# A change to a kernel

A Trainium2 kernel in Tile for eight cores. Each change is traced through the code before it is run; then its result is given, and at the end why.

## The inputs

From the reference program:

~~~python
kernel_name = 'mk_decoder_postln_d1_seqx_r4_0f1b91'
~~~

The reference program's inputs, by name, type and shape, before any split over the cores:

~~~text
x: bfloat16 [16, 256, 512]
ctx_2048: bfloat16 [16, 256, 512]
L0_attn_Wq: bfloat16 [512, 2048]
L0_attn_bq: bfloat16 [2048]
L0_attn_Wk: bfloat16 [512, 512]
L0_attn_bk: bfloat16 [512]
L0_attn_Wv: bfloat16 [512, 512]
L0_attn_bv: bfloat16 [512]
L0_attn_Wo: bfloat16 [2048, 512]
L0_attn_bo: bfloat16 [512]
L0_xattn_w: bfloat16 [512]
L0_xattn_u: bfloat16 [512]
L0_ffn_W: bfloat16 [512, 512]
L0_ffn_bias: bfloat16 [512]
L0_ffn_rw1: bfloat16 [64, 512]
L0_ffn_rb1: bfloat16 [64]
L0_ffn_rw2: bfloat16 [32, 64]
L0_ffn_rb2: bfloat16 [32]
L0_ffn_A: bfloat16 [16, 16, 512]
L0_ffn_B: bfloat16 [16, 512, 16]
L0_ffn_gates: bfloat16 [16]
~~~

## The kernel

This version passes the check below.

~~~python
import numpy as np
import ml_dtypes
import concourse.bass as bass
from concourse import mybir
from concourse.kernels.custom_comms.mesh import tile_mesh_allgather_device
BF = mybir.dt.bfloat16
F = mybir.dt.float32
U32 = mybir.dt.uint32
A = mybir.ActivationFunctionType
OP = mybir.AluOpType
RG = [list(range(8))]
SH = ("core_a", "core_b", "hbm")
H, HKV, D, G = 16, 4, 128, 4
SCALE = 0.25
EPS = 1e-5
def input_shard_spec():
    return {"x": (SH, None, None), "ctx_2048": (SH, None, None)}
def _consts():
    d = np.arange(128)
    eye = np.eye(128)
    rot = np.zeros((128, 128))
    rot[d[0::2], d[1::2]] = -1.0
    rot[d[1::2], d[0::2]] = 1.0
    theta = 1.0 / 10000.0 ** (np.arange(0, 128, 2, dtype=np.float64) / 128)
    ang = np.arange(256)[None, :] * np.repeat(theta, 2)[:, None]
    e0 = np.zeros((128, 128))
    e0[0, :] = 1.0
    iota = np.broadcast_to(np.repeat(np.arange(16), 16)[None, :], (128, 256))
    return np.concatenate([eye, rot, rot.T, e0, np.cos(ang), np.sin(ang), iota], axis=1).astype(ml_dtypes.bfloat16)
def kernel(tc, ins, outs):
    nc = tc.nc
    V, S, T, P, SY = nc.vector, nc.scalar, nc.tensor, nc.gpsimd, nc.sync
    with tc.sbuf_pool(name="cst", bufs=1) as cs, tc.sbuf_pool(name="wk", bufs=2) as wk, \
            tc.sbuf_pool(name="act", bufs=3) as ac, \
            tc.psum_pool(name="mm", bufs=4) as pm, tc.psum_pool(name="po", bufs=1) as po, \
            tc.psum_pool(name="tp", bufs=2) as tpp:
        S.preload_act_table_set("natural_log_exp_and_others")
        cst = cs.tile([128, 1280], BF, name="cst")
        xT = cs.tile([128, 4, 512], BF, tag="sC", name="xT")
        SY.dma_start_transpose(out=xT[:], in_=ins["x"][:].flatten_outer_dims())
        wk_s = cs.tile([128, 4, 512], BF, tag="sA", name="wk_s")
        SY.dma_start(out=wk_s[:], in_=ins["L0_attn_Wk"][:].rearrange("(n p) c -> p n c", p=128))
        SY.dma_start(out=cst[:], in_=nc.inline_tensor(_consts(), name="tables")[:])
        vec = cs.tile([32, 128], BF, name="vec")
        V.memset(vec[:], 0.0)
        S.dma_start(out=vec[0:16, :], in_=ins["L0_attn_bq"][:].rearrange("(h d) -> h d", d=128))
        S.dma_start(out=vec[16:20, :], in_=ins["L0_attn_bk"][:].rearrange("(h d) -> h d", d=128))
        S.dma_start(out=vec[20:24, :], in_=ins["L0_xattn_w"][:].rearrange("(h d) -> h d", d=128))
        S.dma_start(out=vec[24:28, :], in_=ins["L0_xattn_u"][:].rearrange("(h d) -> h d", d=128))
        S.dma_start(out=vec[28:29, 0:64], in_=ins["L0_ffn_rb1"][:].unsqueeze(0))
        wv_s = cs.tile([128, 4, 512], BF, tag="sB", name="wv_s")
        SY.dma_start(out=wv_s[:], in_=ins["L0_attn_Wv"][:].rearrange("(n p) c -> p n c", p=128))
        rowb = cs.tile([128, 3, 512], BF, name="rowb")
        V.memset(rowb[:], 0.0)
        for i, n in enumerate(("L0_attn_bv", "L0_attn_bo", "L0_ffn_bias")):
            S.dma_start(out=rowb[0:1, i, :], in_=ins[n][:].unsqueeze(0))
        wq_s = cs.tile([128, 4, 4, 512], BF, tag="bA", name="wq_s")
        for g in range(4):
            SY.dma_start(out=wq_s[:, g], in_=ins["L0_attn_Wq"][:, g * 512:(g + 1) * 512].rearrange("(n p) c -> p n c", p=128))
        xn = cs.tile([128, 4, 512], BF, name="xn")
        SY.dma_start(out=xn[:], in_=ins["x"][:].flatten_outer_dims().rearrange("(n p) c -> p n c", p=128))
        wo_s = cs.tile([128, 16, 512], BF, tag="bB", name="wo_s")
        for q in range(2):
            SY.dma_start(out=wo_s[:, q * 8:(q + 1) * 8, :], in_=ins["L0_attn_Wo"][q * 1024:(q + 1) * 1024, :].rearrange("(n p) c -> p n c", p=128))
        vT = cs.tile([128, 4, 512], BF, name="vT")
        SY.dma_start_transpose(out=vT[:], in_=ins["ctx_2048"][:].flatten_outer_dims())
        wT = cs.tile([128, 4, 512], BF, name="wT")
        SY.dma_start_transpose(out=wT[:], in_=ins["L0_ffn_W"][:])
        aT = cs.tile([128, 4, 256], BF, name="aT")
        SY.dma_start_transpose(out=aT[:], in_=ins["L0_ffn_A"][:].flatten_outer_dims())
        r1T = cs.tile([128, 4, 64], BF, name="r1T")
        SY.dma_start_transpose(out=r1T[:], in_=ins["L0_ffn_rw1"][:])
        bsb = cs.tile([128, 16, 4, 16], BF, name="bsb")
        SY.dma_start(out=bsb[:], in_=ins["L0_ffn_B"][:].rearrange("e (p j) r -> p e j r", j=4))
        rw2 = cs.tile([32, 64], BF, name="rw2")
        SY.dma_start(out=rw2[:], in_=ins["L0_ffn_rw2"][:])
        rg = cs.tile([128, 2, 16], BF, name="rg")
        SY.dma_start(out=rg[64:65, 0, :], in_=ins["L0_ffn_rb2"][0:16].unsqueeze(0))
        SY.dma_start(out=rg[64:65, 1, :], in_=ins["L0_ffn_gates"][:].unsqueeze(0))
        eye, rot, rotT, e0 = (cst[:, i * 128:(i + 1) * 128] for i in range(4))
        cosb = cst[:, 512:768].unsqueeze(1).to_broadcast([128, 2, 256])
        sinb = cst[:, 768:1024].unsqueeze(1).to_broadcast([128, 2, 256])
        iota = cst[:, 1024:1280]
        def mm(shape=(128, 512), dt=F):
            return pm.tile(list(shape), dt, tag="mm", name="mm")
        epst = cs.tile([128, 1], F, name="epst")
        V.memset(epst[:], EPS)
        vp = tpp.tile([128, 32], BF, tag="tp", name="vp")
        T.transpose(vp[:], vec[:], eye[0:32, 0:32])
        vc = cs.tile([128, 32], F, name="vc")
        V.tensor_copy(out=vc[:], in_=vp[:])
        cn = cs.tile([128, 4], F, name="cn")
        V.tensor_tensor(out=cn[:], in0=vc[:, 20:24], in1=vc[:, 24:28], op=OP.add)
        V.tensor_scalar(out=cn[:], in0=cn[:], scalar1=-1.0, scalar2=None, op0=OP.mult)
        kr = cs.tile([128, 4, 512], BF, name="kr")
        krr = cs.tile([128, 4, 512], BF, name="krr")
        for j in range(4):
            p = mm()
            for c in range(4):
                T.matmul(p[:], lhsT=wk_s[:, c, j * 128:(j + 1) * 128], rhs=xT[:, c, :], start=(c == 0), stop=(c == 3))
            kb = wk.tile([128, 2, 256], BF, tag="kb", name="kb")
            S.activation(out=kb[:], in_=p[:].rearrange("p (b t) -> p b t", b=2), func=A.Identity, bias=vc[:, 16 + j:17 + j])
            kc = wk.tile([128, 2, 256], BF, tag="kc", name="kc")
            ks = wk.tile([128, 2, 256], BF, tag="ks", name="ks")
            V.tensor_tensor(out=kc[:], in0=kb[:], in1=cosb, op=OP.mult)
            V.tensor_tensor(out=ks[:], in0=kb[:], in1=sinb, op=OP.mult)
            p1 = mm()
            T.matmul(p1[:], lhsT=eye, rhs=kc[:].rearrange("p b t -> p (b t)"), start=True, stop=False)
            T.matmul(p1[:], lhsT=rotT, rhs=ks[:].rearrange("p b t -> p (b t)"), start=False, stop=True)
            V.tensor_copy(out=kr[:, j, :], in_=p1[:])
            p2 = mm()
            T.matmul(p2[:], lhsT=rot, rhs=kc[:].rearrange("p b t -> p (b t)"), start=True, stop=False)
            T.matmul(p2[:], lhsT=eye, rhs=ks[:].rearrange("p b t -> p (b t)"), start=False, stop=True)
            S.activation(out=krr[:, j, :], in_=p2[:], func=A.Copy)
        va = cs.tile([128, 4, 4, 130], BF, name="va")
        V.memset(va[:, :, :, 128:130], 1.0)
        for tt in range(4):
            p = mm()
            for c in range(4):
                T.matmul(p[:], lhsT=xT[:, c, tt * 128:(tt + 1) * 128], rhs=wv_s[:, c, :], start=(c == 0), stop=False)
            T.matmul(p[:], lhsT=e0, rhs=rowb[:, 0, :], start=False, stop=True)
            S.activation(out=va[:, tt, :, 0:128], in_=p[:].rearrange("p (j d) -> p j d", j=4), func=A.Copy)
        bp = cs.tile([128, 2, 128, 4], BF, name="bp")
        def prep_ffn():
            for hf in range(2):
                tp = tpp.tile([128, 4, 128], BF, tag="tp", name="tpB")
                for o4 in range(4):
                    src = wk.tile([128, 128], BF, tag="bsrc", name="bsrc")
                    P.tensor_copy(out=src[:].rearrange("p (e r) -> p e r", r=16), in_=bsb[:, hf * 8:(hf + 1) * 8, o4, :])
                    T.transpose(tp[:, o4, :], src[:], eye)
                V.tensor_copy(out=bp[:, hf].rearrange("p a j -> p j a"), in_=tp[:])
            tp = tpp.tile([64, 32], BF, tag="tp", name="tpR")
            T.transpose(tp[:], rw2[:], eye[0:32, 0:32])
            V.memset(r2[64:128, :], 0.0)
            V.tensor_copy(out=r2[0:64, :], in_=tp[:, 0:16])
            V.tensor_tensor(out=r2[64:65, :], in0=rg[64:65, 0, :], in1=rg[64:65, 1, :], op=OP.add)
            for k in range(2):
                V.memset(hs[k][64:128, :], 0.0)
                V.memset(hs[k][64:65, :], 1.0)
        r2 = cs.tile([128, 16], BF, name="r2")
        hs = [cs.tile([128, 128], BF, name=f"hs{k}") for k in range(2)]
        qc = cs.tile([128, 4, 4, 2, 256], BF, name="qc")
        qs = cs.tile([128, 4, 4, 2, 256], BF, name="qs")
        def qproj(j):
            for g in range(4):
                h = g * 4 + j
                p = mm()
                for c in range(4):
                    T.matmul(p[:], lhsT=wq_s[:, g, c, j * 128:(j + 1) * 128], rhs=xT[:, c, :], start=(c == 0), stop=(c == 3))
                qb = ac.tile([128, 2, 256], BF, tag="qb", name="qb")
                S.activation(out=qb[:], in_=p[:].rearrange("p (b t) -> p b t", b=2), func=A.Identity, bias=vc[:, h:h + 1])
                V.tensor_tensor(out=qc[:, j, g], in0=qb[:], in1=cosb, op=OP.mult)
                V.tensor_tensor(out=qs[:, j, g], in0=qb[:], in1=sinb, op=OP.mult)
        on = [cs.tile([128, 4, 4, 128], BF, name=f"on{tt}") for tt in range(4)]
        lsum = cs.tile([128, 4, 16], F, name="lsum")
        def attn(b, j):
            P0 = ac.tile([128, 4, 256], BF, tag="P0", name="P0", bufs=2)
            P1 = ac.tile([128, 4, 128], BF, tag="P1", name="P1", bufs=2)
            for st, gs in ((0, 0), (0, 2), (1, 0)):
                p = mm()
                if st == 0:
                    rc, rs = qc[:, j, gs:gs + 2, b, :], qs[:, j, gs:gs + 2, b, :]
                    dst = P0[:, gs:gs + 2, :]
                    pv = p[:].rearrange("p (g t) -> p g t", g=2)
                else:
                    rc, rs = qc[:, j, :, b, 128:256], qs[:, j, :, b, 128:256]
                    dst = P1[:]
                    pv = p[:].rearrange("p (g t) -> p g t", g=4)
                s0 = b * 256 + st * 128
                T.matmul(pv, lhsT=kr[:, j, s0:s0 + 128], rhs=rc, start=True, stop=False)
                T.matmul(pv, lhsT=krr[:, j, s0:s0 + 128], rhs=rs, start=False, stop=True)
                S.activation(out=dst, in_=pv, func=A.Exp, scale=SCALE)
                if st == 1:
                    P.affine_select(out=P1[:], in_=P1[:], pattern=[[0, 4], [1, 128]], compare_op=OP.is_ge, fill=0.0, base=0, channel_multiplier=-1)
                elif gs == 2:
                    P.affine_select(out=P0[:, :, 0:128], in_=P0[:, :, 0:128], pattern=[[0, 4], [1, 128]], compare_op=OP.is_ge, fill=0.0, base=0, channel_multiplier=-1)
            for th in (1, 0):
                tt = b * 2 + th
                o = po.tile([128, 4, 256], F, tag="o", name="o")
                for g in range(4):
                    if th == 0:
                        T.matmul(o[:, g, 0:129], lhsT=P0[:, g, 0:128], rhs=va[:, b * 2, j, 0:129], start=True, stop=True)
                    else:
                        T.matmul(o[:, g, 0:129], lhsT=P0[:, g, 128:256], rhs=va[:, b * 2, j, 0:129], start=True, stop=False)
                        T.matmul(o[:, g, 0:129], lhsT=P1[:, g, :], rhs=va[:, b * 2 + 1, j, 0:129], start=False, stop=True)
                rl = ac.tile([128, 4], F, tag="rl", name="rl")
                V.reciprocal(rl[:], o[:, :, 128])
                V.tensor_tensor(out=on[tt][:, :, j, :], in0=o[:, :, 0:128], in1=rl[:].unsqueeze(2).to_broadcast([128, 4, 128]), op=OP.mult)
        def ln(ps, out):
            st = wk.tile([128, 6], F, tag="st", name="st")
            mv = wk.tile([128, 2], F, tag="mv", name="mv")
            V.bn_stats(out=st[:], in_=ps)
            V.bn_aggr(out=mv[:], in_=st[:])
            lv = wk.tile([128, 1], F, tag="lv", name="lv")
            S.activation(out=lv[:], in_=mv[:, 1:2], func=A.Ln, bias=epst[:])
            rs = wk.tile([128, 1], F, tag="rs", name="rs")
            S.activation(out=rs[:], in_=lv[:], func=A.Exp, scale=-0.5)
            nm = wk.tile([128, 1], F, tag="nm", name="nm")
            V.scalar_tensor_tensor(out=nm[:], in0=mv[:, 0:1], scalar=-1.0, in1=rs[:], op0=OP.mult, op1=OP.mult)
            S.activation(out=out, in_=ps, func=A.Identity, scale=rs[:], bias=nm[:])
        x1a = cs.tile([128, 4, 512], BF, tag="sA", name="x1a")
        x1 = [x1a[:, tt, :] for tt in range(4)]
        x1Ta = cs.tile([128, 4, 4, 128], BF, tag="sC", name="x1Ta")
        x1T = [x1Ta[:, tt] for tt in range(4)]
        def attn_out(tt):
            oT = wk.tile([128, 16, 128], BF, tag="oT", name="oT")
            for q in range(2):
                tp = tpp.tile([128, 8, 128], BF, tag="tp", name="tpo")
                for i in range(8):
                    h = q * 8 + i
                    T.transpose(tp[:, i, :], on[tt][:, h // 4, h % 4, :], eye)
                if q == 0:
                    V.tensor_copy(out=oT[:, 0:8, :], in_=tp[:])
                else:
                    S.activation(out=oT[:, 8:16, :], in_=tp[:], func=A.Copy)
            p = mm()
            T.matmul(p[:], lhsT=eye, rhs=xn[:, tt, :], start=True, stop=False)
            T.matmul(p[:], lhsT=e0, rhs=rowb[:, 1, :], start=False, stop=False)
            for h in range(16):
                T.matmul(p[:], lhsT=oT[:, h, :], rhs=wo_s[:, h, :], start=False, stop=(h == 15))
            ln(p[:], x1[tt][:])
            tp = tpp.tile([128, 4, 128], BF, tag="tp", name="tpx")
            for c in range(4):
                T.transpose(tp[:, c, :], x1[tt][:, c * 128:(c + 1) * 128], eye)
            V.tensor_copy(out=x1T[tt][:], in_=tp[:])
        prev = {}
        x2a = cs.tile([128, 4, 512], BF, tag="sB", name="x2a")
        x2 = [x2a[:, tt, :] for tt in range(4)]
        x2T = [cs.tile([128, 4, 128], BF, name=f"x2T_{tt}") for tt in range(4)]
        def wkv(tt):
            b, th = tt // 2, tt % 2
            lo = 0
            o_ = wk.tile([128, 4, 129], F, tag="ob", name="ob")
            p_ = wk.tile([128, 4, 129], F, tag="pb", name="pb")
            q_ = wk.tile([128, 4, 129], F, tag="qbs", name="qbs")
            for t_, init, pv in zip((o_, p_, q_), (-1e38, 0.0, 0.0), prev.get(b, (None,) * 3)):
                if th == 0:
                    V.memset(t_[:, :, 0:1], init)
                else:
                    V.tensor_copy(out=t_[:, :, 0:1], in_=pv[:, :, 128:129])
            prev[b] = (o_, p_, q_)
            k = x1T[tt]
            v = vT[:, :, tt * 128:(tt + 1) * 128]
            for c in range(4):
                V.tensor_tensor_scan(out=o_[:, c, lo + 1:lo + 129], data0=k[:, c, :], data1=vc[:, 20 + c:21 + c].to_broadcast([128, 128]),
                                     initial=o_[:, c, lo:lo + 1], op0=OP.max, op1=OP.add)
            dl = wk.tile([128, 4, 128], F, tag="dl", name="dl")
            P.tensor_tensor(out=dl[:], in0=k[:], in1=o_[:, :, lo:lo + 128], op=OP.subtract)
            dx = wk.tile([128, 4, 128], F, tag="dx", name="dx")
            V.tensor_scalar(out=dx[:], in0=dl[:], scalar1=0.0, scalar2=None, op0=OP.max)
            e2 = wk.tile([128, 4, 128], BF, tag="e2", name="e2")
            a2 = dx
            ff = wk.tile([128, 4, 128], F, tag="ff", name="ff")
            S.activation(out=a2[:], in_=dx[:], func=A.Exp, scale=-1.0)
            for c in range(4):
                S.activation(out=ff[:, c, :], in_=dl[:, c, :], func=A.Exp, scale=-1.0, bias=cn[:, c:c + 1])
            V.tensor_scalar(out=dl[:], in0=dl[:], scalar1=0.0, scalar2=None, op0=OP.min)
            S.activation(out=e2[:], in_=dl[:], func=A.Exp)
            ev = wk.tile([128, 4, 128], BF, tag="ev", name="ev")
            V.tensor_tensor(out=ev[:], in0=e2[:], in1=v, op=OP.mult)
            for c in range(4):
                V.tensor_tensor_scan(out=q_[:, c, lo + 1:lo + 129], data0=a2[:, c, :], data1=e2[:, c, :],
                                     initial=q_[:, c, lo:lo + 1], op0=OP.mult, op1=OP.add)
            for c in range(4):
                V.tensor_tensor_scan(out=p_[:, c, lo + 1:lo + 129], data0=a2[:, c, :], data1=ev[:, c, :],
                                     initial=p_[:, c, lo:lo + 1], op0=OP.mult, op1=OP.add)
            t2 = wk.tile([128, 4, 128], F, tag="t2", name="t2")
            V.scalar_tensor_tensor(out=t2[:], in0=ff[:], scalar=1e13, in1=q_[:, :, lo:lo + 128], op0=OP.min, op1=OP.mult)
            lt = wk.tile([128, 4, 128], F, tag="lt", name="lt")
            S.activation(out=lt[:], in_=t2[:], func=A.Ln, bias=1.0)
            rc = lt
            S.activation(out=rc[:], in_=lt[:], func=A.Exp, scale=-1.0)
            t1 = ff
            V.scalar_tensor_tensor(out=t1[:], in0=ff[:], scalar=1e13, in1=p_[:, :, lo:lo + 128], op0=OP.min, op1=OP.mult)
            nu = t1
            P.tensor_tensor(out=nu[:], in0=t1[:], in1=v, op=OP.add)
            y = wk.tile([128, 4, 128], BF, tag="y", name="y")
            V.tensor_tensor(out=y[:], in0=nu[:], in1=rc[:], op=OP.mult)
            p = mm()
            T.matmul(p[:], lhsT=eye, rhs=x1[tt][:], start=True, stop=False)
            for c in range(4):
                T.matmul(p[:, c * 128:(c + 1) * 128], lhsT=y[:, c, :], rhs=eye, start=False, stop=(c == 3))
            ln(p[:], x2[tt][:])
            tp = tpp.tile([128, 4, 128], BF, tag="tp", name="tpy")
            for c in range(4):
                T.transpose(tp[:, c, :], x2[tt][:, c * 128:(c + 1) * 128], eye)
            V.tensor_copy(out=x2T[tt][:], in_=tp[:])
        o_dram = outs[0][:].rearrange("(r b) (h q) c -> b h q r c", b=2, h=2)
        evs = [None]
        def ffn(tt):
            xk = x2T[tt]
            ph = mm((64, 128))
            for c in range(4):
                T.matmul(ph[:], lhsT=r1T[:, c, :], rhs=xk[:, c, :], start=(c == 0), stop=(c == 3))
            pb_ = mm()
            for c in range(4):
                T.matmul(pb_[:], lhsT=xk[:, c, :], rhs=wT[:, c, :], start=(c == 0), stop=False)
            T.matmul(pb_[:], lhsT=eye, rhs=x2[tt][:], start=False, stop=False)
            T.matmul(pb_[:], lhsT=e0, rhs=rowb[:, 2, :], start=False, stop=False)
            pa = mm((128, 2, 128))
            for hf in range(2):
                for c in range(4):
                    T.matmul(pa[:, hf, :], lhsT=aT[:, c, hf * 128:(hf + 1) * 128], rhs=xk[:, c, :], start=(c == 0), stop=(c == 3))
            xa = wk.tile([128, 2, 128], BF, tag="xa", name="xa")
            S.activation(out=xa[:], in_=pa[:], func=A.Copy)
            hb = wk.tile([64, 128], F, tag="hb", name="hb")
            V.tensor_scalar(out=hb[:], in0=ph[:], scalar1=vc[0:64, 28:29], scalar2=None, op0=OP.add)
            hm = wk.tile([64, 128], F, tag="hm", name="hm")
            V.tensor_scalar(out=hm[:], in0=hb[:], scalar1=-40.0, scalar2=None, op0=OP.max)
            S.activation(out=hm[:], in_=hm[:], func=A.Exp, scale=-1.0)
            S.activation(out=hm[:], in_=hm[:], func=A.Ln, bias=1.0)
            S.activation(out=hm[:], in_=hm[:], func=A.Exp, scale=-1.0)
            hv = hs[tt % 2]
            V.tensor_tensor(out=hv[0:64, :], in0=hb[:], in1=hm[:], op=OP.mult)
            pl = mm((128, 16))
            T.matmul(pl[:], lhsT=hv[:], rhs=r2[:], start=True, stop=True)
            lg = wk.tile([128, 16], F, tag="lg", name="lg")
            V.tensor_copy(out=lg[:], in_=pl[:])
            m8 = wk.tile([128, 8], F, tag="m8", name="m8")
            i8 = wk.tile([128, 8], U32, tag="i8", name="i8")
            V.max(out=m8[:], in_=lg[:])
            V.max_index(out=i8[:], in_max=m8[:], in_values=lg[:])
            fi = wk.tile([128, 2], F, tag="fi", name="fi")
            V.tensor_copy(out=fi[:], in_=i8[:, 0:2])
            sw = wk.tile([128, 4], F, tag="sw", name="sw")
            V.tensor_tensor(out=sw[:, 2:3], in0=m8[:, 1:2], in1=m8[:, 0:1], op=OP.subtract)
            S.activation(out=sw[:, 3:4], in_=sw[:, 2:3], func=A.Exp)
            V.tensor_scalar(out=sw[:, 2:3], in0=sw[:, 3:4], scalar1=1.0, scalar2=None, op0=OP.add)
            V.reciprocal(sw[:, 0:1], sw[:, 2:3])
            V.tensor_tensor(out=sw[:, 1:2], in0=sw[:, 0:1], in1=sw[:, 3:4], op=OP.mult)
            c0 = wk.tile([128, 256], BF, tag="c0", name="c0")
            c1 = wk.tile([128, 256], BF, tag="c1", name="c1")
            V.tensor_scalar(out=c0[:], in0=iota, scalar1=fi[:, 0:1], scalar2=sw[:, 0:1], op0=OP.is_equal, op1=OP.mult)
            V.tensor_scalar(out=c1[:], in0=iota, scalar1=fi[:, 1:2], scalar2=sw[:, 1:2], op0=OP.is_equal, op1=OP.mult)
            pc = mm((128, 2, 128))
            for hf in range(2):
                T.matmul(pc[:, hf, :], lhsT=c0[:, hf * 128:(hf + 1) * 128], rhs=eye, start=True, stop=False)
                T.matmul(pc[:, hf, :], lhsT=c1[:, hf * 128:(hf + 1) * 128], rhs=eye, start=False, stop=True)
            wx = wk.tile([128, 2, 128], BF, tag="wx", name="wx")
            V.tensor_tensor(out=wx[:], in0=xa[:], in1=pc[:], op=OP.mult)
            for hf in range(2):
                T.matmul(pb_[:], lhsT=wx[:, hf, :], rhs=bp[:, hf].rearrange("p a j -> p (a j)"), start=False, stop=(hf == 1))
            mine = cs.tile([128, 512], BF, name=f"mine{tt}")
            if tt % 2 == 0:
                evs[0] = cs.tile([128, 2, 8, 512], BF, tag="bA" if tt == 0 else "bB", name=f"every{tt}")
            every = evs[0][:, tt % 2]
            ln(pb_[:], mine[:])
            tile_mesh_allgather_device(tc, every, mine[:], "R p f -> S p R f", replica_groups=RG)
            SY.dma_start(out=o_dram[tt // 2, tt % 2], in_=every)
        for j in range(4):
            qproj(j)
            attn(0, j)
        prep_ffn()
        attn_out(0)
        attn(1, 0)
        attn_out(1)
        wkv(0)
        attn(1, 1)
        attn(1, 2)
        wkv(1)
        attn(1, 3)
        ffn(0)
        attn_out(2)
        ffn(1)
        attn_out(3)
        wkv(2)
        ffn(2)
        wkv(3)
        ffn(3)
~~~

## The check

Each version is built for the chip and then run in the instruction-level simulator with its race detector on. The run must end, and the outputs must be finite and agree with the reference within bounds. A version can fail by a data race, a semaphore race, a deadlock, NaN or inf, wrong values, a read of memory that it has not written, or a refusal by the build. The simulator fills memory that was never written with NaN and refuses most reads of bytes that still belong to an earlier tile. Tile gives a tile its slot at its first write; tiles of one tag take their slots in the order in which the code first writes them, while other ready work may be reordered; a deadlock over slots is found when the kernel is built.

## Change 1, to the kernel above

~~~diff
--- before.py
+++ after.py
@@ -23,45 +23,47 @@
     rot[d[1::2], d[0::2]] = 1.0
     theta = 1.0 / 10000.0 ** (np.arange(0, 128, 2, dtype=np.float64) / 128)
     ang = np.arange(256)[None, :] * np.repeat(theta, 2)[:, None]
+    sgn = np.where(d % 2 == 0, -1.0, 1.0)[:, None]
     e0 = np.zeros((128, 128))
     e0[0, :] = 1.0
     iota = np.broadcast_to(np.repeat(np.arange(16), 16)[None, :], (128, 256))
-    return np.concatenate([eye, rot, rot.T, e0, np.cos(ang), np.sin(ang), iota], axis=1).astype(ml_dtypes.bfloat16)
+    return np.concatenate([eye, rot.T, e0, np.cos(ang), np.sin(ang), sgn * np.sin(ang), iota],
+                          axis=1).astype(ml_dtypes.bfloat16)
 def kernel(tc, ins, outs):
     nc = tc.nc
     V, S, T, P, SY = nc.vector, nc.scalar, nc.tensor, nc.gpsimd, nc.sync
     with tc.sbuf_pool(name="cst", bufs=1) as cs, tc.sbuf_pool(name="wk", bufs=2) as wk, \
             tc.sbuf_pool(name="act", bufs=3) as ac, \
-            tc.psum_pool(name="mm", bufs=4) as pm, tc.psum_pool(name="po", bufs=1) as po, \
+            tc.psum_pool(name="mm", bufs=3) as pm, tc.psum_pool(name="po", bufs=3) as po, \
             tc.psum_pool(name="tp", bufs=2) as tpp:
         S.preload_act_table_set("natural_log_exp_and_others")
-        cst = cs.tile([128, 1280], BF, name="cst")
+        cst = cs.tile([128, 1408], BF, name="cst")
         xT = cs.tile([128, 4, 512], BF, tag="sC", name="xT")
         SY.dma_start_transpose(out=xT[:], in_=ins["x"][:].flatten_outer_dims())
         wk_s = cs.tile([128, 4, 512], BF, tag="sA", name="wk_s")
         SY.dma_start(out=wk_s[:], in_=ins["L0_attn_Wk"][:].rearrange("(n p) c -> p n c", p=128))
-        SY.dma_start(out=cst[:], in_=nc.inline_tensor(_consts(), name="tables")[:])
         vec = cs.tile([32, 128], BF, name="vec")
         V.memset(vec[:], 0.0)
         S.dma_start(out=vec[0:16, :], in_=ins["L0_attn_bq"][:].rearrange("(h d) -> h d", d=128))
         S.dma_start(out=vec[16:20, :], in_=ins["L0_attn_bk"][:].rearrange("(h d) -> h d", d=128))
+        SY.dma_start(out=cst[:], in_=nc.inline_tensor(_consts(), name="tables")[:])
         S.dma_start(out=vec[20:24, :], in_=ins["L0_xattn_w"][:].rearrange("(h d) -> h d", d=128))
         S.dma_start(out=vec[24:28, :], in_=ins["L0_xattn_u"][:].rearrange("(h d) -> h d", d=128))
         S.dma_start(out=vec[28:29, 0:64], in_=ins["L0_ffn_rb1"][:].unsqueeze(0))
         wv_s = cs.tile([128, 4, 512], BF, tag="sB", name="wv_s")
         SY.dma_start(out=wv_s[:], in_=ins["L0_attn_Wv"][:].rearrange("(n p) c -> p n c", p=128))
         rowb = cs.tile([128, 3, 512], BF, name="rowb")
-        V.memset(rowb[:], 0.0)
+        P.memset(rowb[:], 0.0)
         for i, n in enumerate(("L0_attn_bv", "L0_attn_bo", "L0_ffn_bias")):
             S.dma_start(out=rowb[0:1, i, :], in_=ins[n][:].unsqueeze(0))
         wq_s = cs.tile([128, 4, 4, 512], BF, tag="bA", name="wq_s")
         for g in range(4):
             SY.dma_start(out=wq_s[:, g], in_=ins["L0_attn_Wq"][:, g * 512:(g + 1) * 512].rearrange("(n p) c -> p n c", p=128))
-        xn = cs.tile([128, 4, 512], BF, name="xn")
-        SY.dma_start(out=xn[:], in_=ins["x"][:].flatten_outer_dims().rearrange("(n p) c -> p n c", p=128))
         wo_s = cs.tile([128, 16, 512], BF, tag="bB", name="wo_s")
         for q in range(2):
             SY.dma_start(out=wo_s[:, q * 8:(q + 1) * 8, :], in_=ins["L0_attn_Wo"][q * 1024:(q + 1) * 1024, :].rearrange("(n p) c -> p n c", p=128))
+        xn = cs.tile([128, 4, 512], BF, name="xn")
+        SY.dma_start(out=xn[:], in_=ins["x"][:].flatten_outer_dims().rearrange("(n p) c -> p n c", p=128))
         vT = cs.tile([128, 4, 512], BF, name="vT")
         SY.dma_start_transpose(out=vT[:], in_=ins["ctx_2048"][:].flatten_outer_dims())
         wT = cs.tile([128, 4, 512], BF, name="wT")
@@ -77,10 +79,11 @@
         rg = cs.tile([128, 2, 16], BF, name="rg")
         SY.dma_start(out=rg[64:65, 0, :], in_=ins["L0_ffn_rb2"][0:16].unsqueeze(0))
         SY.dma_start(out=rg[64:65, 1, :], in_=ins["L0_ffn_gates"][:].unsqueeze(0))
-        eye, rot, rotT, e0 = (cst[:, i * 128:(i + 1) * 128] for i in range(4))
-        cosb = cst[:, 512:768].unsqueeze(1).to_broadcast([128, 2, 256])
-        sinb = cst[:, 768:1024].unsqueeze(1).to_broadcast([128, 2, 256])
-        iota = cst[:, 1024:1280]
+        eye, rotT, e0 = (cst[:, i * 128:(i + 1) * 128] for i in range(3))
+        cosb, sinb, sgnb = (cst[:, 384 + 256 * i:640 + 256 * i] for i in range(3))
+        iota = cst[:, 1152:1408]
+        def rep(tab, n):
+            return tab.unsqueeze(1).to_broadcast([128, n, 256])
         def mm(shape=(128, 512), dt=F):
             return pm.tile(list(shape), dt, tag="mm", name="mm")
         epst = cs.tile([128, 1], F, name="epst")
@@ -93,34 +96,35 @@
         V.tensor_tensor(out=cn[:], in0=vc[:, 20:24], in1=vc[:, 24:28], op=OP.add)
         V.tensor_scalar(out=cn[:], in0=cn[:], scalar1=-1.0, scalar2=None, op0=OP.mult)
         kr = cs.tile([128, 4, 512], BF, name="kr")
-        krr = cs.tile([128, 4, 512], BF, name="krr")
-        for j in range(4):
+        kcs = {}
+        def kproj(j):
             p = mm()
             for c in range(4):
                 T.matmul(p[:], lhsT=wk_s[:, c, j * 128:(j + 1) * 128], rhs=xT[:, c, :], start=(c == 0), stop=(c == 3))
-            kb = wk.tile([128, 2, 256], BF, tag="kb", name="kb")
+            kb = ac.tile([128, 2, 256], BF, tag="kb", name="kb", bufs=2)
             S.activation(out=kb[:], in_=p[:].rearrange("p (b t) -> p b t", b=2), func=A.Identity, bias=vc[:, 16 + j:17 + j])
-            kc = wk.tile([128, 2, 256], BF, tag="kc", name="kc")
-            ks = wk.tile([128, 2, 256], BF, tag="ks", name="ks")
-            V.tensor_tensor(out=kc[:], in0=kb[:], in1=cosb, op=OP.mult)
-            V.tensor_tensor(out=ks[:], in0=kb[:], in1=sinb, op=OP.mult)
+            kc = ac.tile([128, 2, 256], BF, tag="kc", name="kc", bufs=3)
+            ks = ac.tile([128, 2, 256], BF, tag="ks", name="ks", bufs=3)
+            V.tensor_tensor(out=kc[:], in0=kb[:], in1=rep(cosb, 2), op=OP.mult)
+            V.tensor_tensor(out=ks[:], in0=kb[:], in1=rep(sinb, 2), op=OP.mult)
+            kcs[j] = kc, ks
+        def krope(j):
+            kc, ks = kcs[j]
             p1 = mm()
             T.matmul(p1[:], lhsT=eye, rhs=kc[:].rearrange("p b t -> p (b t)"), start=True, stop=False)
             T.matmul(p1[:], lhsT=rotT, rhs=ks[:].rearrange("p b t -> p (b t)"), start=False, stop=True)
             V.tensor_copy(out=kr[:, j, :], in_=p1[:])
-            p2 = mm()
-            T.matmul(p2[:], lhsT=rot, rhs=kc[:].rearrange("p b t -> p (b t)"), start=True, stop=False)
-            T.matmul(p2[:], lhsT=eye, rhs=ks[:].rearrange("p b t -> p (b t)"), start=False, stop=True)
-            S.activation(out=krr[:, j, :], in_=p2[:], func=A.Copy)
         va = cs.tile([128, 4, 4, 130], BF, name="va")
-        V.memset(va[:, :, :, 128:130], 1.0)
-        for tt in range(4):
+        P.memset(va[:, :, :, 128:130], 1.0)
+        def vproj(tt):
             p = mm()
             for c in range(4):
                 T.matmul(p[:], lhsT=xT[:, c, tt * 128:(tt + 1) * 128], rhs=wv_s[:, c, :], start=(c == 0), stop=False)
             T.matmul(p[:], lhsT=e0, rhs=rowb[:, 0, :], start=False, stop=True)
             S.activation(out=va[:, tt, :, 0:128], in_=p[:].rearrange("p (j d) -> p j d", j=4), func=A.Copy)
         bp = cs.tile([128, 2, 128, 4], BF, name="bp")
+        r2 = cs.tile([128, 16], BF, name="r2")
+        hs = [cs.tile([128, 128], BF, name=f"hs{k}") for k in range(2)]
         def prep_ffn():
             for hf in range(2):
                 tp = tpp.tile([128, 4, 128], BF, tag="tp", name="tpB")
@@ -131,62 +135,61 @@
                 V.tensor_copy(out=bp[:, hf].rearrange("p a j -> p j a"), in_=tp[:])
             tp = tpp.tile([64, 32], BF, tag="tp", name="tpR")
             T.transpose(tp[:], rw2[:], eye[0:32, 0:32])
-            V.memset(r2[64:128, :], 0.0)
+            P.memset(r2[64:128, :], 0.0)
             V.tensor_copy(out=r2[0:64, :], in_=tp[:, 0:16])
             V.tensor_tensor(out=r2[64:65, :], in0=rg[64:65, 0, :], in1=rg[64:65, 1, :], op=OP.add)
             for k in range(2):
-                V.memset(hs[k][64:128, :], 0.0)
-                V.memset(hs[k][64:65, :], 1.0)
-        r2 = cs.tile([128, 16], BF, name="r2")
-        hs = [cs.tile([128, 128], BF, name=f"hs{k}") for k in range(2)]
-        qc = cs.tile([128, 4, 4, 2, 256], BF, name="qc")
-        qs = cs.tile([128, 4, 4, 2, 256], BF, name="qs")
-        def qproj(j):
-            for g in range(4):
-                h = g * 4 + j
-                p = mm()
-                for c in range(4):
-                    T.matmul(p[:], lhsT=wq_s[:, g, c, j * 128:(j + 1) * 128], rhs=xT[:, c, :], start=(c == 0), stop=(c == 3))
-                qb = ac.tile([128, 2, 256], BF, tag="qb", name="qb")
-                S.activation(out=qb[:], in_=p[:].rearrange("p (b t) -> p b t", b=2), func=A.Identity, bias=vc[:, h:h + 1])
-                V.tensor_tensor(out=qc[:, j, g], in0=qb[:], in1=cosb, op=OP.mult)
-                V.tensor_tensor(out=qs[:, j, g], in0=qb[:], in1=sinb, op=OP.mult)
+                P.memset(hs[k][64:128, :], 0.0)
+                P.memset(hs[k][64:65, :], 1.0)
+        qr = [cs.tile([128, 4, 4, 256], BF, name=f"qr{b}") for b in range(2)]
+        def qproj(b, g):
+            qb = ac.tile([128, 4, 256], BF, tag="qb", name="qb")
+            qw = ac.tile([128, 4, 256], BF, tag="qw", name="qw")
+            for jp in range(2):
+                p = mm((128, 2, 256))
+                for jj in range(2):
+                    j = jp * 2 + jj
+                    for c in range(4):
+                        T.matmul(p[:, jj, :], lhsT=wq_s[:, g, c, j * 128:(j + 1) * 128], rhs=xT[:, c, b * 256:(b + 1) * 256],
+                                 start=(c == 0), stop=(c == 3))
+                    S.activation(out=qb[:, j, :], in_=p[:, jj, :], func=A.Identity, bias=vc[:, g * 4 + j:g * 4 + j + 1])
+            S.dma_start(out=qw[0:128:2], in_=qb[1:128:2])
+            S.dma_start(out=qw[1:128:2], in_=qb[0:128:2])
+            V.tensor_tensor(out=qr[b][:, g], in0=qb[:], in1=rep(cosb, 4), op=OP.mult)
+            for jp in range(2):
+                P.tensor_tensor(out=qw[:, jp * 2:jp * 2 + 2], in0=qw[:, jp * 2:jp * 2 + 2], in1=rep(sgnb, 2), op=OP.mult)
+            V.tensor_tensor(out=qr[b][:, g], in0=qr[b][:, g], in1=qw[:], op=OP.add)
         on = [cs.tile([128, 4, 4, 128], BF, name=f"on{tt}") for tt in range(4)]
-        lsum = cs.tile([128, 4, 16], F, name="lsum")
-        def attn(b, j):
+        rl = cs.tile([128, 2, 4, 2, 4], F, name="rl")
+        def attn(b, g):
             P0 = ac.tile([128, 4, 256], BF, tag="P0", name="P0", bufs=2)
             P1 = ac.tile([128, 4, 128], BF, tag="P1", name="P1", bufs=2)
-            for st, gs in ((0, 0), (0, 2), (1, 0)):
-                p = mm()
-                if st == 0:
-                    rc, rs = qc[:, j, gs:gs + 2, b, :], qs[:, j, gs:gs + 2, b, :]
-                    dst = P0[:, gs:gs + 2, :]
-                    pv = p[:].rearrange("p (g t) -> p g t", g=2)
-                else:
-                    rc, rs = qc[:, j, :, b, 128:256], qs[:, j, :, b, 128:256]
-                    dst = P1[:]
-                    pv = p[:].rearrange("p (g t) -> p g t", g=4)
-                s0 = b * 256 + st * 128
-                T.matmul(pv, lhsT=kr[:, j, s0:s0 + 128], rhs=rc, start=True, stop=False)
-                T.matmul(pv, lhsT=krr[:, j, s0:s0 + 128], rhs=rs, start=False, stop=True)
-                S.activation(out=dst, in_=pv, func=A.Exp, scale=SCALE)
-                if st == 1:
-                    P.affine_select(out=P1[:], in_=P1[:], pattern=[[0, 4], [1, 128]], compare_op=OP.is_ge, fill=0.0, base=0, channel_multiplier=-1)
-                elif gs == 2:
-                    P.affine_select(out=P0[:, :, 0:128], in_=P0[:, :, 0:128], pattern=[[0, 4], [1, 128]], compare_op=OP.is_ge, fill=0.0, base=0, channel_multiplier=-1)
-            for th in (1, 0):
-                tt = b * 2 + th
-                o = po.tile([128, 4, 256], F, tag="o", name="o")
-                for g in range(4):
-                    if th == 0:
-                        T.matmul(o[:, g, 0:129], lhsT=P0[:, g, 0:128], rhs=va[:, b * 2, j, 0:129], start=True, stop=True)
-                    else:
-                        T.matmul(o[:, g, 0:129], lhsT=P0[:, g, 128:256], rhs=va[:, b * 2, j, 0:129], start=True, stop=False)
-                        T.matmul(o[:, g, 0:129], lhsT=P1[:, g, :], rhs=va[:, b * 2 + 1, j, 0:129], start=False, stop=True)
-                rl = ac.tile([128, 4], F, tag="rl", name="rl")
-                V.reciprocal(rl[:], o[:, :, 128])
-                V.tensor_tensor(out=on[tt][:, :, j, :], in0=o[:, :, 0:128], in1=rl[:].unsqueeze(2).to_broadcast([128, 4, 128]), op=OP.mult)
-        def ln(ps, out):
+            q = qr[b][:, g]
+            s0 = b * 256
+            for jp in range(2):
+                p = mm((128, 2, 256))
+                for jj in range(2):
+                    T.matmul(p[:, jj], lhsT=kr[:, jp * 2 + jj, s0:s0 + 128], rhs=q[:, jp * 2 + jj, :], start=True, stop=True)
+                S.activation(out=P0[:, jp * 2:jp * 2 + 2, :], in_=p[:], func=A.Exp, scale=SCALE)
+            P.affine_select(out=P0[:, :, 0:128], in_=P0[:, :, 0:128], pattern=[[0, 4], [1, 128]], compare_op=OP.is_ge, fill=0.0, base=0, channel_multiplier=-1)
+            p = mm((128, 4, 128))
+            for j in range(4):
+                T.matmul(p[:, j], lhsT=kr[:, j, s0 + 128:s0 + 256], rhs=q[:, j, 128:256], start=True, stop=True)
+            S.activation(out=P1[:], in_=p[:], func=A.Exp, scale=SCALE)
+            P.affine_select(out=P1[:], in_=P1[:], pattern=[[0, 4], [1, 128]], compare_op=OP.is_ge, fill=0.0, base=0, channel_multiplier=-1)
+            for th in range(2):
+                for jp in range(2):
+                    o = po.tile([128, 2, 256], F, tag="o", name="o")
+                    for jj in range(2):
+                        j = jp * 2 + jj
+                        T.matmul(o[:, jj, 0:129], lhsT=P0[:, j, th * 128:(th + 1) * 128], rhs=va[:, b * 2, j, 0:129], start=True, stop=(th == 0))
+                        if th == 1:
+                            T.matmul(o[:, jj, 0:129], lhsT=P1[:, j, :], rhs=va[:, b * 2 + 1, j, 0:129], start=False, stop=True)
+                    r = rl[:, b, g, th, jp * 2:jp * 2 + 2]
+                    V.reciprocal(r, o[:, :, 128])
+                    V.tensor_tensor(out=on[b * 2 + th][:, g, jp * 2:jp * 2 + 2, :], in0=o[:, :, 0:128],
+                                    in1=r.unsqueeze(2).to_broadcast([128, 2, 128]), op=OP.mult)
+        def ln(ps, out, fast=False):
             st = wk.tile([128, 6], F, tag="st", name="st")
             mv = wk.tile([128, 2], F, tag="mv", name="mv")
             V.bn_stats(out=st[:], in_=ps)
@@ -195,15 +198,21 @@
             S.activation(out=lv[:], in_=mv[:, 1:2], func=A.Ln, bias=epst[:])
             rs = wk.tile([128, 1], F, tag="rs", name="rs")
             S.activation(out=rs[:], in_=lv[:], func=A.Exp, scale=-0.5)
-            nm = wk.tile([128, 1], F, tag="nm", name="nm")
-            V.scalar_tensor_tensor(out=nm[:], in0=mv[:, 0:1], scalar=-1.0, in1=rs[:], op0=OP.mult, op1=OP.mult)
-            S.activation(out=out, in_=ps, func=A.Identity, scale=rs[:], bias=nm[:])
+            if fast:
+                V.tensor_scalar(out=out, in0=ps, scalar1=mv[:, 0:1], scalar2=rs[:], op0=OP.subtract, op1=OP.mult)
+            else:
+                nm = wk.tile([128, 1], F, tag="nm", name="nm")
+                V.scalar_tensor_tensor(out=nm[:], in0=mv[:, 0:1], scalar=-1.0, in1=rs[:], op0=OP.mult, op1=OP.mult)
+                S.activation(out=out, in_=ps, func=A.Identity, scale=rs[:], bias=nm[:])
         x1a = cs.tile([128, 4, 512], BF, tag="sA", name="x1a")
         x1 = [x1a[:, tt, :] for tt in range(4)]
         x1Ta = cs.tile([128, 4, 4, 128], BF, tag="sC", name="x1Ta")
         x1T = [x1Ta[:, tt] for tt in range(4)]
         def attn_out(tt):
             oT = wk.tile([128, 16, 128], BF, tag="oT", name="oT")
+            p = mm()
+            T.matmul(p[:], lhsT=eye, rhs=xn[:, tt, :], start=True, stop=False)
+            T.matmul(p[:], lhsT=e0, rhs=rowb[:, 1, :], start=False, stop=False)
             for q in range(2):
                 tp = tpp.tile([128, 8, 128], BF, tag="tp", name="tpo")
                 for i in range(8):
@@ -213,12 +222,9 @@
                     V.tensor_copy(out=oT[:, 0:8, :], in_=tp[:])
                 else:
                     S.activation(out=oT[:, 8:16, :], in_=tp[:], func=A.Copy)
-            p = mm()
-            T.matmul(p[:], lhsT=eye, rhs=xn[:, tt, :], start=True, stop=False)
-            T.matmul(p[:], lhsT=e0, rhs=rowb[:, 1, :], start=False, stop=False)
             for h in range(16):
                 T.matmul(p[:], lhsT=oT[:, h, :], rhs=wo_s[:, h, :], start=False, stop=(h == 15))
-            ln(p[:], x1[tt][:])
+            ln(p[:], x1[tt][:], fast=(tt == 3))
             tp = tpp.tile([128, 4, 128], BF, tag="tp", name="tpx")
             for c in range(4):
                 T.transpose(tp[:, c, :], x1[tt][:, c * 128:(c + 1) * 128], eye)
@@ -229,58 +235,64 @@
         x2T = [cs.tile([128, 4, 128], BF, name=f"x2T_{tt}") for tt in range(4)]
         def wkv(tt):
             b, th = tt // 2, tt % 2
-            lo = 0
             o_ = wk.tile([128, 4, 129], F, tag="ob", name="ob")
-            p_ = wk.tile([128, 4, 129], F, tag="pb", name="pb")
-            q_ = wk.tile([128, 4, 129], F, tag="qbs", name="qbs")
-            for t_, init, pv in zip((o_, p_, q_), (-1e38, 0.0, 0.0), prev.get(b, (None,) * 3)):
+            p_ = wk.tile([128, 4, 129], BF, tag="pb", name="pb")
+            q_ = wk.tile([128, 4, 129], BF, tag="qbs", name="qbs")
+            a2 = wk.tile([128, 4, 129], F, tag="a2", name="a2")
+            e2 = wk.tile([128, 4, 129], BF, tag="e2", name="e2")
+            ev = wk.tile([128, 4, 129], BF, tag="ev", name="ev")
+            P.memset(a2[:, :, 0:1], 0.0)
+            for t_, init, pv in zip((o_, ev, e2), (-1e38, 0.0, 0.0), prev.get(b, (None,) * 3)):
                 if th == 0:
-                    V.memset(t_[:, :, 0:1], init)
+                    P.memset(t_[:, :, 0:1], init)
                 else:
-                    V.tensor_copy(out=t_[:, :, 0:1], in_=pv[:, :, 128:129])
+                    P.tensor_copy(out=t_[:, :, 0:1], in_=pv[:, :, 128:129])
             prev[b] = (o_, p_, q_)
             k = x1T[tt]
             v = vT[:, :, tt * 128:(tt + 1) * 128]
-            for c in range(4):
-                V.tensor_tensor_scan(out=o_[:, c, lo + 1:lo + 129], data0=k[:, c, :], data1=vc[:, 20 + c:21 + c].to_broadcast([128, 128]),
-                                     initial=o_[:, c, lo:lo + 1], op0=OP.max, op1=OP.add)
             dl = wk.tile([128, 4, 128], F, tag="dl", name="dl")
-            P.tensor_tensor(out=dl[:], in0=k[:], in1=o_[:, :, lo:lo + 128], op=OP.subtract)
-            dx = wk.tile([128, 4, 128], F, tag="dx", name="dx")
-            V.tensor_scalar(out=dx[:], in0=dl[:], scalar1=0.0, scalar2=None, op0=OP.max)
-            e2 = wk.tile([128, 4, 128], BF, tag="e2", name="e2")
-            a2 = dx
-            ff = wk.tile([128, 4, 128], F, tag="ff", name="ff")
-            S.activation(out=a2[:], in_=dx[:], func=A.Exp, scale=-1.0)
-            for c in range(4):
-                S.activation(out=ff[:, c, :], in_=dl[:, c, :], func=A.Exp, scale=-1.0, bias=cn[:, c:c + 1])
-            V.tensor_scalar(out=dl[:], in0=dl[:], scalar1=0.0, scalar2=None, op0=OP.min)
-            S.activation(out=e2[:], in_=dl[:], func=A.Exp)
-            ev = wk.tile([128, 4, 128], BF, tag="ev", name="ev")
-            V.tensor_tensor(out=ev[:], in0=e2[:], in1=v, op=OP.mult)
-            for c in range(4):
-                V.tensor_tensor_scan(out=q_[:, c, lo + 1:lo + 129], data0=a2[:, c, :], data1=e2[:, c, :],
-                                     initial=q_[:, c, lo:lo + 1], op0=OP.mult, op1=OP.add)
-            for c in range(4):
-                V.tensor_tensor_scan(out=p_[:, c, lo + 1:lo + 129], data0=a2[:, c, :], data1=ev[:, c, :],
-                                     initial=p_[:, c, lo:lo + 1], op0=OP.mult, op1=OP.add)
-            t2 = wk.tile([128, 4, 128], F, tag="t2", name="t2")
-            V.scalar_tensor_tensor(out=t2[:], in0=ff[:], scalar=1e13, in1=q_[:, :, lo:lo + 128], op0=OP.min, op1=OP.mult)
+            gg = wk.tile([128, 4, 128], BF, tag="gg", name="gg")
+            ff = wk.tile([128, 4, 128], BF, tag="ff", name="ff")
+            t1 = wk.tile([128, 4, 128], BF, tag="t1", name="t1")
+            t2 = wk.tile([128, 4, 128], BF, tag="t2", name="t2")
             lt = wk.tile([128, 4, 128], F, tag="lt", name="lt")
-            S.activation(out=lt[:], in_=t2[:], func=A.Ln, bias=1.0)
-            rc = lt
-            S.activation(out=rc[:], in_=lt[:], func=A.Exp, scale=-1.0)
-            t1 = ff
-            V.scalar_tensor_tensor(out=t1[:], in0=ff[:], scalar=1e13, in1=p_[:, :, lo:lo + 128], op0=OP.min, op1=OP.mult)
-            nu = t1
-            P.tensor_tensor(out=nu[:], in0=t1[:], in1=v, op=OP.add)
+            rc = wk.tile([128, 4, 128], BF, tag="rc", name="rc")
             y = wk.tile([128, 4, 128], BF, tag="y", name="y")
-            V.tensor_tensor(out=y[:], in0=nu[:], in1=rc[:], op=OP.mult)
+            nh = 2
+            w_ = 4 // nh
+            for hh in range(nh):
+                cc = slice(hh * w_, (hh + 1) * w_)
+                for c in range(hh * w_, (hh + 1) * w_):
+                    V.tensor_tensor_scan(out=o_[:, c, 1:129], data0=k[:, c, :], data1=vc[:, 20 + c:21 + c].to_broadcast([128, 128]),
+                                         initial=o_[:, c, 0:1], op0=OP.max, op1=OP.add)
+                V.tensor_tensor(out=dl[:, cc], in0=k[:, cc], in1=o_[:, cc, 0:128], op=OP.subtract)
+                S.activation(out=a2[:, cc, 1:129], in_=dl[:, cc], func=A.Exp, scale=-1.0)
+                S.activation(out=gg[:, cc], in_=dl[:, cc], func=A.Exp)
+                for c in range(hh * w_, (hh + 1) * w_):
+                    S.activation(out=ff[:, c, :], in_=dl[:, c, :], func=A.Exp, scale=-1.0, bias=cn[:, c:c + 1])
+            for hh in range(nh):
+                cc = slice(hh * w_, (hh + 1) * w_)
+                def flat(t_):
+                    return t_[:, cc].rearrange("p c t -> p (c t)")
+                V.tensor_scalar(out=a2[:, cc, 1:129], in0=a2[:, cc, 1:129], scalar1=1.0, scalar2=None, op0=OP.min)
+                V.tensor_scalar(out=e2[:, cc, 1:129], in0=gg[:, cc], scalar1=1.0, scalar2=None, op0=OP.min)
+                V.tensor_tensor_scan(out=flat(q_), data0=flat(a2), data1=flat(e2), initial=0.0, op0=OP.mult, op1=OP.add)
+                V.tensor_scalar(out=ff[:, cc], in0=ff[:, cc], scalar1=1e13, scalar2=None, op0=OP.min)
+                V.tensor_tensor(out=t2[:, cc], in0=ff[:, cc], in1=q_[:, cc, 0:128], op=OP.mult)
+                S.activation(out=lt[:, cc], in_=t2[:, cc], func=A.Ln, bias=1.0)
+                S.activation(out=rc[:, cc], in_=lt[:, cc], func=A.Exp, scale=-1.0)
+                V.tensor_tensor(out=ev[:, cc, 1:129], in0=e2[:, cc, 1:129], in1=v[:, cc], op=OP.mult)
+                V.tensor_tensor_scan(out=flat(p_), data0=flat(a2), data1=flat(ev), initial=0.0, op0=OP.mult, op1=OP.add)
+                V.tensor_tensor(out=t1[:, cc], in0=ff[:, cc], in1=p_[:, cc, 0:128], op=OP.mult)
+                V.tensor_tensor(out=t1[:, cc], in0=t1[:, cc], in1=v[:, cc], op=OP.add)
+            for hh in range(nh):
+                cc = slice(hh * w_, (hh + 1) * w_)
+                V.tensor_tensor(out=y[:, cc], in0=t1[:, cc], in1=rc[:, cc], op=OP.mult)
             p = mm()
             T.matmul(p[:], lhsT=eye, rhs=x1[tt][:], start=True, stop=False)
             for c in range(4):
                 T.matmul(p[:, c * 128:(c + 1) * 128], lhsT=y[:, c, :], rhs=eye, start=False, stop=(c == 3))
-            ln(p[:], x2[tt][:])
+            ln(p[:], x2[tt][:], fast=(tt == 3))
             tp = tpp.tile([128, 4, 128], BF, tag="tp", name="tpy")
             for c in range(4):
                 T.transpose(tp[:, c, :], x2[tt][:, c * 128:(c + 1) * 128], eye)
@@ -292,6 +304,28 @@
             ph = mm((64, 128))
             for c in range(4):
                 T.matmul(ph[:], lhsT=r1T[:, c, :], rhs=xk[:, c, :], start=(c == 0), stop=(c == 3))
+            hb = wk.tile([64, 128], F, tag="hb", name="hb")
+            hm = wk.tile([64, 128], F, tag="hm", name="hm")
+            V.tensor_scalar(out=hm[:], in0=ph[:], scalar1=vc[0:64, 28:29], scalar2=-40.0, op0=OP.add, op1=OP.max)
+            V.tensor_scalar(out=hb[:], in0=ph[:], scalar1=vc[0:64, 28:29], scalar2=None, op0=OP.add)
+            S.activation(out=hm[:], in_=hm[:], func=A.Exp, scale=-1.0)
+            S.activation(out=hm[:], in_=hm[:], func=A.Ln, bias=1.0)
+            S.activation(out=hm[:], in_=hm[:], func=A.Exp, scale=-1.0)
+            hv = hs[tt % 2]
+            V.tensor_tensor(out=hv[0:64, :], in0=hb[:], in1=hm[:], op=OP.mult)
+            pl = mm((128, 16))
+            T.matmul(pl[:], lhsT=hv[:], rhs=r2[:], start=True, stop=True)
+            m8 = wk.tile([128, 8], F, tag="m8", name="m8")
+            i8 = wk.tile([128, 8], U32, tag="i8", name="i8")
+            V.max(out=m8[:], in_=pl[:])
+            sw = wk.tile([128, 4], F, tag="sw", name="sw")
+            S.activation(out=sw[:, 2:3], in_=m8[:, 0:1], func=A.Exp, scale=-1.0, bias=m8[:, 1:2])
+            S.activation(out=sw[:, 3:4], in_=sw[:, 2:3], func=A.Ln, bias=1.0)
+            S.activation(out=sw[:, 0:1], in_=sw[:, 3:4], func=A.Exp, scale=-1.0)
+            V.max_index(out=i8[:], in_max=m8[:], in_values=pl[:])
+            fi = wk.tile([128, 2], F, tag="fi", name="fi")
+            V.tensor_copy(out=fi[:], in_=i8[:, 0:2])
+            V.tensor_tensor(out=sw[:, 1:2], in0=sw[:, 0:1], in1=sw[:, 2:3], op=OP.mult)
             pb_ = mm()
             for c in range(4):
                 T.matmul(pb_[:], lhsT=xk[:, c, :], rhs=wT[:, c, :], start=(c == 0), stop=False)
@@ -303,31 +337,6 @@
                     T.matmul(pa[:, hf, :], lhsT=aT[:, c, hf * 128:(hf + 1) * 128], rhs=xk[:, c, :], start=(c == 0), stop=(c == 3))
             xa = wk.tile([128, 2, 128], BF, tag="xa", name="xa")
             S.activation(out=xa[:], in_=pa[:], func=A.Copy)
-            hb = wk.tile([64, 128], F, tag="hb", name="hb")
-            V.tensor_scalar(out=hb[:], in0=ph[:], scalar1=vc[0:64, 28:29], scalar2=None, op0=OP.add)
-            hm = wk.tile([64, 128], F, tag="hm", name="hm")
-            V.tensor_scalar(out=hm[:], in0=hb[:], scalar1=-40.0, scalar2=None, op0=OP.max)
-            S.activation(out=hm[:], in_=hm[:], func=A.Exp, scale=-1.0)
-            S.activation(out=hm[:], in_=hm[:], func=A.Ln, bias=1.0)
-            S.activation(out=hm[:], in_=hm[:], func=A.Exp, scale=-1.0)
-            hv = hs[tt % 2]
-            V.tensor_tensor(out=hv[0:64, :], in0=hb[:], in1=hm[:], op=OP.mult)
-            pl = mm((128, 16))
-            T.matmul(pl[:], lhsT=hv[:], rhs=r2[:], start=True, stop=True)
-            lg = wk.tile([128, 16], F, tag="lg", name="lg")
-            V.tensor_copy(out=lg[:], in_=pl[:])
-            m8 = wk.tile([128, 8], F, tag="m8", name="m8")
-            i8 = wk.tile([128, 8], U32, tag="i8", name="i8")
-            V.max(out=m8[:], in_=lg[:])
-            V.max_index(out=i8[:], in_max=m8[:], in_values=lg[:])
-            fi = wk.tile([128, 2], F, tag="fi", name="fi")
-            V.tensor_copy(out=fi[:], in_=i8[:, 0:2])
-            sw = wk.tile([128, 4], F, tag="sw", name="sw")
-            V.tensor_tensor(out=sw[:, 2:3], in0=m8[:, 1:2], in1=m8[:, 0:1], op=OP.subtract)
-            S.activation(out=sw[:, 3:4], in_=sw[:, 2:3], func=A.Exp)
-            V.tensor_scalar(out=sw[:, 2:3], in0=sw[:, 3:4], scalar1=1.0, scalar2=None, op0=OP.add)
-            V.reciprocal(sw[:, 0:1], sw[:, 2:3])
-            V.tensor_tensor(out=sw[:, 1:2], in0=sw[:, 0:1], in1=sw[:, 3:4], op=OP.mult)
             c0 = wk.tile([128, 256], BF, tag="c0", name="c0")
             c1 = wk.tile([128, 256], BF, tag="c1", name="c1")
             V.tensor_scalar(out=c0[:], in0=iota, scalar1=fi[:, 0:1], scalar2=sw[:, 0:1], op0=OP.is_equal, op1=OP.mult)
@@ -344,26 +353,44 @@
             if tt % 2 == 0:
                 evs[0] = cs.tile([128, 2, 8, 512], BF, tag="bA" if tt == 0 else "bB", name=f"every{tt}")
             every = evs[0][:, tt % 2]
-            ln(pb_[:], mine[:])
+            ln(pb_[:], mine[:], fast=(tt == 3))
             tile_mesh_allgather_device(tc, every, mine[:], "R p f -> S p R f", replica_groups=RG)
             SY.dma_start(out=o_dram[tt // 2, tt % 2], in_=every)
         for j in range(4):
-            qproj(j)
-            attn(0, j)
+            kproj(j)
+            if j >= 2:
+                krope(j - 2)
+        for tt in range(2):
+            vproj(tt)
+            krope(tt + 2)
+        qproj(0, 0)
+        vproj(2)
+        vproj(3)
+        qproj(0, 1)
+        attn(0, 0)
+        qproj(0, 2)
+        attn(0, 1)
+        qproj(0, 3)
+        attn(0, 2)
+        qproj(1, 0)
+        attn(0, 3)
+        attn_out(0)
+        qproj(1, 1)
+        attn_out(1)
+        attn(1, 0)
+        wkv(0)
+        qproj(1, 2)
+        attn(1, 1)
+        qproj(1, 3)
+        attn(1, 2)
         prep_ffn()
-        attn_out(0)
-        attn(1, 0)
-        attn_out(1)
-        wkv(0)
-        attn(1, 1)
-        attn(1, 2)
         wkv(1)
         attn(1, 3)
+        attn_out(2)
         ffn(0)
-        attn_out(2)
-        ffn(1)
         attn_out(3)
         wkv(2)
+        ffn(1)
+        wkv(3)
         ffn(2)
-        wkv(3)
         ffn(3)
~~~

### Trace

1. The hunks, in order.
- `_consts`: drops `rot`, adds `sgn * np.sin(ang)`; width becomes 1408.
- Pools: `mm` 4→3, `po` 1→3 slots, `tp` 2.
- DMA order moves; `rowb` and `va` memsets go to GpSimd.
- K path: split into `kproj`/`krope`, `krr` removed, tags `kb`, `kc`, `ks` in `ac`.
- `qproj(b, g)`: `qb` becomes [128, 4, 256], new `qw`, `qr`, with pair-swapping DMAs.
- `attn(b, g)`: one matmul per score, `o` becomes [128,2,256], `rl` becomes one tile.
- `ln(fast)`, and `attn_out` with `p` opened early.
- `wkv`: flattened scans, bf16 `p_`/`q_`, clamps after Exp.
- `ffn`: router moved first, reading `pl` in PSUM.
- Call order: `qproj(1, 1..3)` now follow `attn_out(0)`.

2. Table columns: eye 0:128, rotT 128:256, e0 256:384. The generator `384 + 256 * i:640 + 256 * i` gives cos 384:640, sin 640:896, sgn·sin 896:1152. Iota is 1152:1408. The concatenation has that order and that sum.

3. Is the rotation the same? Before, the score was kr·(q cos) + krr·(q sin), with krr = Rᵀkc + ks = Rᵀkr, so it equals kr·(q cos + R(q sin)). R gives −x[1] in row 0 and x[0] in row 1. Now `qw[0:128:2]` takes `qb[1:128:2]`, and the odd rows take the even ones. `sgn` is −1 on even and +1 on odd rows, and sin repeats per pair. The values match. Each DMA covers 64 partitions with step 2 in dim 0, where the Trainium skill's SBUF and DMA pages place partition movement. Both halves of `qw` are written before the GpSimd multiply reads it, and Tile sees these accesses.

4. Head indices: weight column `g*512 + j*128`, bias `g * 4 + j`, K head `jp * 2 + jj`, and output `on[b * 2 + th][:, g, jp * 2:jp * 2 + 2, :]`. `attn_out` reads `h // 4, h % 4`, that is g, j. For g=3, jp=1, jj=1 this is head 15 with K head 3, as before. The masks are t − p ≥ 0 on the two diagonal blocks.

5. PSUM: 3 + 3 + 2 = 8 tiles. `[128, 2, 256]` F is 2 KiB, one bank; the largest `tp` tile, `[128, 8, 128]` BF, is also 2 KiB. Does a second `start=True` in a bank harm the first group? In `qproj`, group jj=0 ends at c=3 before jj=1 starts, and `attn` does the same. The skill's PSUM page says the start clears bits and not data, so finished columns survive. `o[:, 0]` with th=1 runs both of its matmuls before `o[:, 1]` starts. The ScalarE read of `p[:, 0]` and the next matmul share a bank, which Tile serializes.

6. K slots: the order is k0, k1, k2, r0, k3, r1, v0, r2, v1, r3. `kc` has 3 slots; the fourth tile comes after `krope(0)`, which frees the first. Batch 0 reads va tiles 0 and 1, written before `attn(0, 0)`; tiles 2 and 3 precede batch 1.

7. Tag sC: `x1Ta` shares one slot with `xT`, and its first write, the copy ending `attn_out(0)`, comes before `qproj(1, 1..3)` in the code. Are stale bytes read, or does a cycle form? A release depends on all accessors, so the copy waits for the matmuls of `qproj(1, 3)`. Do these wait for the copy? The `mm` tiles between are the `attn_out(0)` p, two of qproj(1,1), the `attn_out(1)` p, three of attn(1,0), the `wkv(0)` p, two of qproj(1,2), three of attn(1,1), and two of qproj(1,3). `wkv(0)` p is first written by `lhsT=eye, rhs=x1[tt][:]`, which needs only `ln`. It then holds one slot while y waits, and two slots still turn over. In `tp`, `tpx(0)` holds one slot; both `tpo` tiles of `attn_out(1)` pass through the other, then `tpx(1)` holds it. No further `tp` tile is needed before qproj(1,3), since `prep_ffn` follows it. `qb`, `qw`, `P0`, `P1` and `o` never need `x1T`. The wait is long, but ready work may pass it and no cycle closes.

8. Other shared slots: `every0` (bA) follows the last `wq_s` read; `every2` (bB) follows `attn_out(3)`, the last `wo_s` reader; `x2a` follows `vproj(3)`.

9. `ffn` in three `mm` slots: ph, pl, pb_, then pa after ph, pc after pl. Only pb_ persists, until its `ln`. `attn_out` p held across transposes needs only `tp`.

10. `wkv` scans: column 0 of `a2` is 0, so at each of the 129-element boundaries the state becomes e2[0] or ev[0]. For th=0 that is 0.0; for th=1, the zip pairs `ev` with old `p_` and `e2` with old `q_`, column 128. `flat` covers 2×129 contiguous elements, all written: column 0 by GpSimd, 1:129 by the clamps and the product with v. Reads of `q_[:, cc, 0:128]` are the exclusive prefix, as before.

11. Overflow: for th=0, `o_` column 0 is −1e38, so dl[0] is about 1e38. `S.activation(out=gg[:, cc], in_=dl[:, cc], func=A.Exp)` then gives +inf or a saturated value. The old code clamped before Exp. Does it spread? The sole reader is `op0=OP.min` with 1.0, giving 1, the old value. `a2` is exp(−1e38) = 0 and `ff` is 0. No inf meets a zero, so outputs stay finite. Whether an intermediate inf alone counts is not shown by these lines.

12. bf16 `p_`/`q_` carry rounding between blocks and in the prefix, relative 2⁻⁹; y was already bf16 and the result is normalized. The printed lines show no rule against a bf16 scan output.

13. Router: exp(m1−m0), ln(1+e), exp(−) gives 1/(1+e); the second weight multiplies by e. `V.max` and `max_index` read one PSUM input, which is legal for VectorE. GpSimd operands (`a2`, `qw`, `rowb`, `hs`, `P0`) are all SBUF. `fast` computes (x − mean)·rs, the same function. Removed tables and tiles outweigh new ones: `qc`, `qs`, `krr` are 36 KiB against 16 KiB of `qr` and about 20 KiB of rotation buffers; `wk` shrinks by the old kb/kc/ks and the fp32-to-bf16 changes.

14. Weighing: values, slots and banks close. The riskiest new access is the `x1Ta` slot taken over from `xT`, closed by the release that waits for all accessors and by the early `eye` matmul in `wkv(0)`. The remaining doubt is the transient inf in `gg`, absorbed by `scalar1=1.0` with min. The forecast is a pass, with inf on the way as the main alternative.

Verdict before the run: it passes the check (chance of passing: 66 in 100).

### Result

The version produced NaN or inf.

~~~text
concourse.bass_interp.WorkerFailure: Worker process crashed during simulation: 1 (exit code 1), 2 (exit code 1), 3 (exit code 1), 4 (exit code 1), 5 (exit code 1), 6 (exit code 1), 7 (exit code 1), 8 (exit code 1)
Worker 1 raised bass_rust.NonfiniteError: dt.float32@dl_790_set:[[512, 128], [1, 256]]_acted has 256 nonfinite elements, 0.78125%
(The other workers' errors are in this exception's `raised`, and on stderr.)
~~~

## Trying a fix

Step 11 found it. The message's 256 nonfinite elements in `dl`, [128, 256], are 128 partitions times column 0 of two channels, as `gg`'s Exp of about 1e38 gives when `th == 0`. The seed -1e38 must become one whose Exp stays finite and still exceeds 1.

~~~diff
--- before.py
+++ after.py
@@ -243,5 +243,5 @@
             ev = wk.tile([128, 4, 129], BF, tag="ev", name="ev")
             P.memset(a2[:, :, 0:1], 0.0)
-            for t_, init, pv in zip((o_, ev, e2), (-1e38, 0.0, 0.0), prev.get(b, (None,) * 3)):
+            for t_, init, pv in zip((o_, ev, e2), (-60.0, 0.0, 0.0), prev.get(b, (None,) * 3)):
                 if th == 0:
                     P.memset(t_[:, :, 0:1], init)
~~~

A normalized row of 512 keeps |k| below 22.7, so the first `dl` lies between 37 and 83, its Exp is below 1e37, and `e2` still clamps to 1. The max still picks k, and `a2` and `ff` meet prefixes that are 0. No space or order changes. What remains is a second fault in the later, unreached parts: `ffn`'s router reading PSUM, or bf16 scan precision. Chance of passing: 84 in 100.

The patched version passed the check.

The run confirms that a seed whose Exp stays finite removes the only fault the check reported. It was not run on a chip. The patch cures the fault and keeps the moved clamps; it gives up a seed that serves any `k`, and now rests on the normalized row's bound. "The seed -1e38 must become one" is too strong: a minimum with 0.0 on the input of `gg`'s Exp would also keep it finite.

## Why change 1 failed

The rule comes from the message and the check's "NaN or inf": an activation whose result holds nonfinite elements is refused, whatever reads it later. The original kernel was protected by its `OP.min` on `dl` before Exp.

On a chip the later minimum with 1.0 would turn the inf into 1, so only the checker objects.

The trace in hindsight. Step 11 went wrong. It derived the overflow, "gives +inf or a saturated value", then dropped it with "Whether an intermediate inf alone counts is not shown by these lines". The check pointed to it: its list of failures names NaN or inf on its own beside wrong values, and does not limit it there to the outputs. Step 14 then treated the inf as "absorbed" and ranked it below a pass, although it is certain on every schedule. The moved clamp was the signal, since the old code took the minimum before `S.activation(out=e2[:], in_=dl[:], func=A.Exp)`.

Step 7 has a false sentence: "No further `tp` tile is needed before qproj(1,3)". `wkv(0)` takes `tpy` before it in the code. Its conclusion still stands, because nothing in `qproj(1, 2)`, `attn(1, 1)` or `qproj(1, 3)` uses that tag, and the patched version, which leaves the slots as they were, passed. Step 12 gives the bf16 rounding as relative 2⁻⁹. With 8 significant bits it can reach about 2⁻⁸ for one rounding. The run did not fail on this, and the patched version kept the bf16 tiles.

To carry over. When a change moves a clamp from before an Exp to after it, put the sentinel initial value through the Exp: this check refuses an inf in the activation's own result even if the next instruction would bound it.
